# A change to a kernel

A Trainium2 kernel in raw Bass. Each change is traced through the code before it is run; then its result is given, and at the end why.

## The inputs

From the reference program:

~~~python
kernel_name = 'mk_conv_seq_d2_conv_nchw96_r2_13c71b'
~~~

The reference program's inputs, by name, type and shape:

~~~text
x: float32 [16, 48, 32, 32]
L0_conv_fc1_w: float32 [48, 48]
L0_conv_fc1_b: float32 [48]
L0_conv_fc1_s: float32 [48]
L0_conv_fc1_t: float32 [48]
L0_conv_ew: float32 [96, 96]
L0_conv_eb: float32 [96]
L0_conv_es: float32 [96]
L0_conv_et: float32 [96]
L0_conv_fc2_w: float32 [48, 96]
L0_conv_fc2_b: float32 [48]
L0_conv_fc2_s: float32 [48]
L0_conv_fc2_t: float32 [48]
L1_conv_w_f: float32 [192, 96, 3, 3]
L1_conv_b_f: float32 [192]
L1_conv_w_b: float32 [192, 96, 3, 3]
L1_conv_b_b: float32 [192]
L1_conv_w_proj: float32 [48, 96]
L1_conv_gamma: float32 [48]
L1_conv_beta: float32 [48]
~~~

## The kernel

This version passes the check below. Parts that the changes do not touch are left out, as marked.

~~~python
from contextlib import ExitStack
import concourse.bass as bass
from concourse import mybir
F32 = mybir.dt.float32
F32R = mybir.dt.float32r
U16 = mybir.dt.uint16
BF16 = mybir.dt.bfloat16
ALU = mybir.AluOpType
ACT = mybir.ActivationFunctionType
AX_X = mybir.AxisListType.X
P = 128
B, C, H, W = 16, 48, 32, 32
O = 2 * C
WS = 8
NODES = WS * WS
K = 9
KN = K - 1
PAIRS = B // 2
WROWS = H // WS
GROUPS = WROWS * PAIRS
WIN = 2 * (W // WS)
GN = WIN * NODES
HG = GN // 2
CHUNK = 512
CHUNKS = GROUPS * HG // CHUNK
HALF = 64
TOP = HALF + C
E9 = NODES * K
E8 = NODES * KN
Q = WIN // 2
SLOT = (W + 1) * B + 2
TAPS = 3
BX = B // 2
NX = BX * W
EPS = 1e-5
LOWEST = -3.0e38
def split(t):
# ... lines 38 to 45 stand in the diff
    with ExitStack() as ctx:
        def sem(name):
            return ctx.enter_context(nc.semaphore(name))
# ... lines 49 to 58 stand in the diff
            a = sb_in(s01)
            jcol_sb = a("jcol_sb", [P, 1], F32)
            we_hi = a("we_hi", [P, 3, O], F32R)
            we_lo = a("we_lo", [P, 3, O], F32R)
# ... lines 63 to 82 stand in the diff
                ib = a("ib", [P, 2, Q, E8], U16)
                with ExitStack() as s1w:
                    before_onehot = sb_in(s1w)
                    id_raw = before_onehot("id_raw", [P, E9], F32)
                    we_raw = before_onehot("we_raw", [P, 2, O], F32)
                    we_mul = before_onehot("we_mul", [P, O], F32)
                    we_add = before_onehot("we_add", [P, 2, O], F32)
                    we = before_onehot("we", [P, 3, O], F32)
# ... lines 91 to 97 stand in the diff
                idx = a("idx", [P, 2, Q, KN], U16)
                gel = a("gel", [O, 2, 2, E8], F32)
                selfg = a("selfg", [O, 2, GN], F32)
                hmax = a("hmax", [O, 2, GN], F32)
                ident = a("ident", [P, E8], F32R)
                minus = a("minus", [P, P], F32R)
                mask_l = a("mask_l", [NODES, 2, NODES], BF16)
                mask_r = a("mask_r", [NODES, Q, NODES], BF16)
        with ExitStack() as s2:
            a = sb_in(s2)
            wp_sb = a("wp_sb", [O, HALF], F32)
# ... lines 109 to 117 left out
            wl_hi = a("wl_hi", [P, 2, 2, TAPS, TOP], F32R)
            wl_lo = a("wl_lo", [P, 2, 2, TAPS, TOP], F32R)
            h2 = a("h2", [C, 2, 2, NX], F32)
# ... lines 121 to 128 left out
            y_sb = a("y_sb", [P, H // 2, B * W], F32)
        pz = ctx.enter_context(nc.psum_tensor("pz", [P, 4, 512], F32))
        p_edge = ctx.enter_context(nc.psum_tensor("p_edge", [P, 2, 512], F32))
        p_keys = ctx.enter_context(nc.psum_tensor("p_keys", [P, 512], F32))
# ... lines 133 to 144 stand in the diff
            wl_loaded wl_scaled wl_split scan_init gates tanh_if tanh_go cells cell_parts tanh_c
            h2_ready h_hi h_lo hist0 hist1 consts2 wp_ready hp_loaded0 hp_loaded1 y_mm y_kept y_stats
            fold comb_mm stat x1r_pads x1r_loaded relus summed outs""".split()
        S = {n: sem(n) for n in names}
        block = ctx.enter_context(nc.Block())
        def reg(v, lo, n):
            return slice(v + lo, v + lo + n) if isinstance(v, int) else bass.ds(v + lo, n)
        def later(v, n=1):
            return not isinstance(v, int) or v >= n
        def nth(j, b, k):
            return j * 2 + (b + k), (b + k) % 2, j + (b + k) // 2
        def exists(g):
            return not isinstance(g, int) or 0 <= g < GROUPS
# ... lines 158 to 168 left out
        def one_row(t, i):
            return t[:, reg(i, 0, 1)].rearrange("p o n -> p (o n)")
        def chunks(engine, chunk):
            def three(j):
                for k in (1, 2, 3):
                    chunk(j * 3 + k, k % 3, j + k // 3)
            chunk(0, 0, 0)
            three(0)
            with engine.Fori(1, CHUNKS // 3 - 1) as j:
                three(j)
            three(CHUNKS // 3 - 1)
        def slots(t, g):
            wr, p = g // PAIRS, g % PAIRS
            return t[HALF:TOP, reg(wr * WS, 0, WS), 0:(W + 1) * B] \
                .rearrange("c r (h n) -> c h r n", h=2)[:, :, :, reg(p * (W + 1), 1, W)]
        def by_row(t):
            return t.rearrange("c (h r w) -> c h r w", h=2, w=W)
        def h_rows(t, row, x):
            at = (W + 1) * BX * x + 1
            return t[0:C, reg(row, 0, 1), at:at + (W + 1) * BX] \
# ... lines 189 to 244 stand in the diff
                for s in range(2):
                    sp.dma_start(ib[HALF * s:HALF * s + HALF, b],
                                 idx_d[reg(g, 0, 1)].rearrange("o (t s) n k -> s o t (n k)", s=2)[s]
                                 .to_broadcast([HALF, Q, E8])).then_inc(S["idx_here"], 16)
            def store_x1(g, b, n):
                sp.wait_ge(S["x1_sum"], g + 1)
                wr = g // PAIRS
                p = g % PAIRS
                for h in range(2):
                    dst = x1_d[reg(wr * WS, 0, WS), :, reg(p, h * PAIRS, 1)]
# ... lines 255 to 283 stand in the diff
                sp.dma_start(wl_raw[:], wl).then_inc(S["wl_loaded"], 16)
# ... lines 285 to 291 stand in the diff
            store_x1(GROUPS - 2, 0, GROUPS // 2 - 1)
            store_x1(GROUPS - 1, 1, GROUPS // 2 - 1)
            for b in range(2):
                sp.wait_ge(S[f"x1_stored{b}"], 32 * (GROUPS // 2))
# ... lines 296 to 298 left out
            def store_h(s, x):
                sp.wait_ge(S["h2_ready"], s * 4 + (2 * x + 2))
                for d, row in ((0, s), (1, s * -1 + (H - 1))):
                    dst = hist_d[reg(row, 0, 1), d, :, BX * x:BX * x + BX].rearrange("o c b w -> (o c) (b w)")
                    sp.dma_start(dst, h2[:, x, d]).then_inc(S[f"hist{x}"], 16)
# ... lines 304 to 340 left out
            with sp.Fori(0, H // 8) as j:
                sp.wait_ge(S["summed"], j * 4 + 4)
                for q in range(2):
                    sp.dma_start(out[q, :, reg(j * 4, 0, 4)], y_sb[HALF * q:HALF * q + C, reg(j * 4, 0, 4)]) \
# ... lines 345 to 347 left out
        def _(pe):
            pe.wait_ge(S["consts0"], 48)
            def norms(c, b, first=False, last=False):
                pe.wait_ge(S["y_sq_ready"], c + 1)
# ... lines 352 to 359 stand in the diff
                    .then_inc(S["fc1_done"], 1)
                if later(c):
                    norms(c - 1, (b - 1) % 3, first=(c == 1))
            pe.wait_ge(S["x_in0"], 16)
# ... lines 364 to 373 stand in the diff
                          mask_r[:].rearrange("p t n -> p (t n)"), start=True, stop=False, skip_group_check=True)
                for w in range(WIN):
                    lo, at = NODES * w, NODES * (w // 2)
                    mm = pe.matmul(p_keys[HALF * (w % 2):HALF * (w % 2) + HALF, at:at + NODES],
                                   kl[0:C + 1, b, lo:lo + NODES], kr[0:C + 1, b, lo:lo + NODES],
# ... lines 379 to 393 stand in the diff
                pe.wait_ge(S["ab_high"], g + 1)
                for k in range(2):
                    mm = pe.matmul(p_edge[:, k, 0:4 * O], minus[:],
                                   ab_hi[:, b, 2 * k:2 * k + 2].rearrange("p q a o -> p (q a o)"),
                                   start=False, stop=True, skip_group_check=True)
                mm.then_inc(S["edge_rest"], 1)
            def own(g, b, n):
# ... lines 401 to 410 stand in the diff
                    pe.wait_ge(S["ab_low"], g + 1)
                pe.wait_ge(S["onehots"], g * 2 + (t // 2 + 1))
                if t > 1 or later(g):
                    pe.wait_ge(S["gelus"], g * 4 + (t - 1))
                for n, (part, which, moving) in enumerate(((ab_hi, 1, onehot[:, b, t]), (ab_lo, 1, onehot[:, b, t]),
                                                           (ab_hi, 0, ident[:]), (ab_lo, 0, ident[:]))):
                    for s in range(2):
                        rows = slice(HALF * s, HALF * s + HALF)
                        mm = pe.matmul(pz[0:O, 2 * (t % 2) + s, :], part[rows, b, t, which], moving[rows],
                                       start=(n == 0), stop=(n == 3))
                mm.then_inc(S["z_done"], 1)
            def fc2(g, b, n):
                pe.wait_ge(S["self_maxed"], g + 1)
                pe.wait_ge(S["self_gel"], GROUPS if isinstance(g, int) and g + 3 > GROUPS else g + 3)
                pe.matmul(p_out[HALF:TOP, :], w2_sb[:, :], hmax[:, b], start=True, stop=True) \
                    .then_inc(S["fc2_done"], 1)
            def turn(j, b):
                def on(k, stage):
                    if exists(nth(j, b, k)[0]):
                        stage(*nth(j, b, k))
                g = nth(j, b, 0)[0]
                gather(g, 0, b)
                on(1, edges_rest)
                on(1, own)
                gather(g, 1, b)
                on(-1, fc2)
                gather(g, 2, b)
# ... lines 438 to 452 stand in the diff
            pe.wait_ge(S["wl_split"], 2)
            def gates(s, x):
                for m in range(2):
                    if later(s):
                        pe.wait_ge(S["tanh_go" if m else "tanh_if"], s * 8 + (4 * x - 4))
                    for d in range(2):
                        if m == 0 and later(s):
                            pe.wait_ge(S["h_hi"], s * 4 + (2 * x + d - 3))
                        row = s if d == 0 else s * -1 + (H - 1)
                        o = pz[0:TOP, 2 * x + m, NX * d:NX * d + NX]
                        n = 0
                        for src, wgt in ((xh_hi, wl_hi), (xh_hi, wl_lo), (xh_lo, wl_hi)):
                            if n == 6 and m == 0 and later(s):
                                pe.wait_ge(S["h_lo"], s * 4 + (2 * x + d - 3))
                            for t in range(TAPS):
                                at = (W + 1) * BX * x + t
                                rhs = src[0:TOP, reg(row, 0, 1), at:at + (W + 1) * BX] \
                                    .rearrange("p o (b w) -> p (o b) w", w=W + 1)[:, :, 0:W]
                                mm = pe.matmul(o, wgt[0:TOP, d, m, t], rhs, start=(n == 0), stop=(n == 8))
                                n += 1
                    mm.then_inc(S["gates"], 1)
            def project(i, b, n):
# ... lines 475 to 477 left out
                for q in range(2):
                    mm = pe.matmul(p_y[b][HALF * q:HALF * q + HALF, :], wp_sb[:, :], hp[:, b, q],
                                   start=True, stop=True)
                mm.then_inc(S["y_mm"], 1)
# ... lines 482 to 505 left out
            for q in range(2):
                mm = pe.matmul(p_comb[:, 4 * q:4 * q + 2], comb_sb[:, q], mv[:, :], start=True, stop=True)
            mm.then_inc(S["comb_mm"], 1)
        @block.scalar
        def _(act):
            act.wait_ge(S["t1_ready"], 2)
            act.activation(t1_root[:], col1_sb[:, 1:2], ACT.Sqrt, scale=0.0).then_inc(S["table_here"], 1)
# ... lines 513 to 521 stand in the diff
            chunks(act, chunk)
# ... lines 523 to 529 stand in the diff
                    act.wait_ge(S["z_done"], g * 4 - 4)
                act.activation(ab_hi[:, b].rearrange("p (k q) a o -> p k (q a o)", k=2), p_edge[:, :, 0:4 * O],
                               ACT.Copy).then_inc(S["ab_high"], 1)
            def ab_low(g, b, n):
                act.wait_ge(S["edge_rest"], g + 1)
                act.activation(ab_lo[:, b].rearrange("p (k q) a o -> p k (q a o)", k=2), p_edge[:, :, 0:4 * O],
                               ACT.Copy).then_inc(S["ab_low"], 1)
            def self_gelu(g, b, n):
                act.wait_ge(S["self_mm"], g + 1)
                if later(g, 2):
                    act.wait_ge(S["self_maxed"], g - 1)
                act.activation(selfg[:, b], p_out[0:O, :], ACT.Gelu).then_inc(S["self_gel"], 1)
            def gelu(g, t):
                act.wait_ge(S["z_done"], g * 4 + (t + 1))
                if t >= 2 or later(g):
                    act.wait_ge(S["maxed"], g * 4 + (t - 1))
                act.activation(gel[:, t % 2], pz[0:O, 2 * (t % 2):2 * (t % 2) + 2, :], ACT.Gelu) \
                    .then_inc(S["gelus"], 1)
            def fc2_out(g, b, n):
# ... lines 549 to 555 stand in the diff
                act.activation(slots(xh_hi, g), by_row(kl[HALF:TOP, b]), ACT.Copy).then_inc(S["x1_hi"], 1)
            def turn(j, b):
                def on(k, stage):
                    if exists(nth(j, b, k)[0]):
                        stage(*nth(j, b, k))
                g = nth(j, b, 0)[0]
# ... lines 562 to 564 left out
                gelu(g, 1)
                on(-2, x1_high)
                gelu(g, 2)
# ... lines 568 to 574 stand in the diff
            ab_high(1, 1, 0)
            turns(act, turn)
            x1_high(GROUPS - 2, 0, GROUPS // 2 - 1)
            fc2_out(GROUPS - 1, 1, GROUPS // 2 - 1)
            x1_high(GROUPS - 1, 1, GROUPS // 2 - 1)
            act.wait_ge(S["scan_init"], 4)
            def tanh_gate(s, x, m, d, dst, at):
                act.activation(dst[HALF * d:HALF * d + C, x],
                               pz[at:at + C, 2 * x + m, NX * d:NX * d + NX], ACT.Tanh) \
                    .then_inc(S["tanh_go" if m else "tanh_if"], 1)
            def gate_i(s, x):
                act.wait_ge(S["gates"], s * 4 + (2 * x + 1))
                if later(s):
# ... lines 588 to 601 left out
            def keep(i, b):
                act.wait_ge(S["y_mm"], i + 1)
                act.activation(one_row(y_sb, i), p_y[b], ACT.Copy).then_inc(S["y_kept"], 1)
            def step(s, b, projects=False):
                for x in range(2):
                    gates_g_o(s, x)
                    act.wait_ge(S["cells"], s * 2 + (x + 1))
                    act.activation(tc[0:TOP, x], c2[0:TOP, x], ACT.Tanh, scale=0.5).then_inc(S["tanh_c"], 1)
# ... lines 610 to 641 left out
            act.wait_ge(S["stat"], 8)
            with act.Fori(0, H // 2) as i:
                act.activation(one_row(y_sb, i), one_row(y_sb, i), ACT.Relu, bias=st[:, 7:8],
# ... lines 645 to 691 stand in the diff
        def _(dve):
            dve.wait_ge(S["consts0"], 48)
            dve.tensor_tensor(t1[:, 0:1], col1_sb[:, 0:1], col1_sb[:, 1:2], ALU.mult).then_inc(S["t1_ready"], 1)
            dve.wait_ge(S["t1_ready"], 1)
# ... lines 696 to 733 stand in the diff
            dve.tensor_scalar(mask_l[:], by_use[:, 0:2], LOWEST, None, ALU.mult).then_inc(S["masks_set"], 1)
            dve.tensor_copy(mask_r[:], by_use[:, 0:Q]).then_inc(S["masks_set"], 1)
            for s in range(2):
                for q in range(2):
# ... lines 738 to 743 stand in the diff
                if part == 0:
                    dve.wait_ge(S["keys_done"], g + 1)
                    passed(dve, "dve_passed")
# ... lines 747 to 751 left out
                if later(n):
# ... lines 753 to 768 left out
            def maxima(g, b, n, t):
# ... lines 770 to 772 left out
                dst = hmax[:, b, HG * (t // 2):HG * (t // 2) + HG] \
# ... lines 774 to 776 left out
            def scan_weights(part):
                if part == 0:
                    dve.wait_ge(S["wl_loaded"], 16)
                    n = 0
                    for aps in ([wl_raw[:, d, 0] for d in range(2)],
                                [wl_raw[:, d, 1, :, HALF:TOP] for d in range(2)],
                                [wl_raw[0:C, d] for d in range(2)]):
                        for ap in aps:
                            dve.tensor_scalar(ap, ap, 0.5, None, ALU.mult).then_inc(S["wl_scaled"], 1)
# ... lines 786 to 793 left out
            def turn(j, b):
                now = nth(j, b, 0)
                last = not exists(nth(j, b, 1)[0])
                def on(k, stage, *part):
                    if exists(nth(j, b, k)[0]):
                        stage(*nth(j, b, k), *part)
# ... lines 800 to 805 left out
                maxima(*now, 2)
                maxima(*now, 3)
                self_max(*now)
# ... lines 809 to 818 stand in the diff
                topk(2, 0, 1, part)
            turns(dve, turn)
            for b in range(2):
                dve.wait_ge(S[f"x1_stored{b}"], 32 * (GROUPS // 2))
            dve.wait_ge(S["x1_split"], GROUPS)
# ... lines 824 to 826 left out
            def cell(s, x, last=False):
                dve.wait_ge(S["tanh_if"], s * 8 + (4 * x + 4))
                if later(s):
                    dve.wait_ge(S["cells"], s * 2 + (x - 1))
                dve.scalar_tensor_tensor(cu[0:TOP, x], tf[0:TOP, x], 1.0, c2[0:TOP, x], ALU.add, ALU.mult)
                dve.wait_ge(S["tanh_go"], s * 8 + (4 * x + 2))
                dve.scalar_tensor_tensor(cv[0:TOP, x], ti[0:TOP, x], 1.0, tg[0:TOP, x], ALU.add, ALU.mult) \
# ... lines 834 to 840 left out
                for d in range(2):
                    at = HALF * d
                    dve.scalar_tensor_tensor(h2[:, x, d], to[at:at + C, x], 1.0, tc[at:at + C, x],
                                             ALU.add, ALU.mult).then_inc(S["h2_ready"], 1)
                if last:
                    return
                for d, row in ((0, s + 1), (1, s * -1 + (H - 2))):
                    dve.wait_ge(S["h_hi"], s * 4 + (2 * x + d + 1))
                    dve.tensor_tensor(h_rows(xh_lo, row, x), h2[:, x, d].rearrange("p (b w) -> p b w", w=W),
                                      h_rows(xh_hi, row, x).bitcast(F32), ALU.subtract).then_inc(S["h_lo"], 1)
            def stats(i):
                dve.wait_ge(S["y_kept"], i + 1)
                dve.bn_stats(one_row(bst, i), one_row(y_sb, i)).then_inc(S["y_stats"], 1)
# ... lines 854 to 863 left out
            dve.tensor_scalar(wp_sb[:], wp_sb[:], 0.5, None, ALU.mult).then_inc(S["wp_ready"], 1)
# ... lines 865 to 883 left out
            dve.tensor_scalar(st[:, 2:3], st[:, 1:2], EPS, None, ALU.add).then_inc(ST, 1)
            dve.wait_ge(ST, 4)
            dve.reciprocal(st[:, 4:5], st[:, 3:4]).then_inc(ST, 1)
            dve.wait_ge(ST, 5)
            dve.tensor_tensor(st[:, 5:6], st[:, 4:5], gb_sb[:, 0:1], ALU.mult).then_inc(ST, 1)
            dve.wait_ge(ST, 6)
            dve.tensor_tensor(st[:, 6:7], st[:, 5:6], p_comb[:, 0:1], ALU.mult).then_inc(ST, 1)
            dve.wait_ge(ST, 7)
            dve.tensor_tensor(st[:, 7:8], gb_sb[:, 1:2], st[:, 6:7], ALU.subtract).then_inc(ST, 1)
            dve.wait_ge(S["x1r_loaded"], 16 * (H // 2 + 4))
            with dve.Fori(0, H // 4) as j:
                dve.wait_ge(S["relus"], j * 2 + 2)
                for k in range(2):
                    row = one_row(y_sb, j * 2 + k)[0:TOP]
                    dve.tensor_tensor(row, row, one_row(x1r, j * 2 + k)[0:TOP], ALU.add).then_inc(S["summed"], 1)
def kernel(**inputs):
# ... lines 900 to 922 left out
    wedge = z((P, 2, O), np.float32)
    wedge[0:C] = wedge[HALF:TOP] = ewt.transpose(1, 0, 2)
    wedge[TOP, 0] = f["L0_conv_eb"]
    edge_shift = z((P, 2, O), np.float32)
    edge_shift[TOP, 0] = f["L0_conv_et"]
    ident9 = np.repeat(np.eye(NODES, dtype=np.float32), K, axis=1)
    w2 = np.ascontiguousarray(f["L0_conv_fc2_w"].T)
    wl = z((P, 2, 2, TAPS, TOP), np.float32)
    for d, (wn, bn) in enumerate((("L1_conv_w_f", "L1_conv_b_f"), ("L1_conv_w_b", "L1_conv_b_b"))):
        mid = f[wn][:, :, 1, :].reshape(4, C, 2, C, TAPS)
        for gate in range(4):
            m, at = gate // 2, HALF * (gate % 2)
# ... lines 935 to 947 left out
    arrays = dict(xs=xs, xrow=xrow, w1=w1, ones_sel=ones_sel, col1=col1, jcol=jcol, wedge=wedge,
                  edge_scale=f["L0_conv_es"], edge_shift=edge_shift, ident9=ident9, w2=w2, col2=col2,
# ... lines 950 to 959 left out
~~~

## The check

Each version is built for the chip and then run in the instruction-level simulator with its race detector on. The run must end, and the outputs must be finite and agree with the reference within bounds. A version can fail by a data race, a semaphore race, a deadlock, NaN or inf, wrong values, a read of memory that it has not written, or a refusal by the build. The simulator fills memory that was never written with NaN and refuses most reads of bytes that still belong to an earlier tile.

## Change 1, to the kernel above

~~~diff
--- before.py
+++ after.py
@@ -38,8 +38,8 @@
     return t.rearrange("p (h n) -> p h n", h=2)
 def build(nc, xs, xrow, w1, ones_sel, col1, jcol, wedge, edge_scale, edge_shift, ident9, w2, col2,
           wl, wp, gb, comb, out):
-    y_d = nc.dram_tensor("y_d", [2, C, 3, GROUPS * HG], F32, kind="Internal").ap()
-    nr_d = nc.dram_tensor("nr_d", [3, CHUNKS, 2, 2, HG], F32, kind="Internal").ap()
+    y_d = nc.dram_tensor("y_d", [2, 2, C, GROUPS * HG], F32, kind="Internal").ap()
+    xn_d = nc.dram_tensor("xn_d", [2, C + 1, GROUPS * HG], F32, kind="Internal").ap()
     idx_d = nc.dram_tensor("idx_d", [GROUPS, WIN, NODES, KN], U16, kind="Internal").ap()
     x1_d = nc.dram_tensor("x1_d", [H, C, B, W], F32, kind="Internal").ap()
     hist_d = nc.dram_tensor("hist_d", [H, 2, C, B, W], F32, kind="Internal").ap()
@@ -49,10 +49,29 @@
         def sb_in(stack):
             return lambda name, shape, dt: stack.enter_context(nc.sbuf_tensor(name, shape, dt))
         sb = sb_in(ctx)
+        with ExitStack() as sx:
+            a = sb_in(sx)
+            a("before_stage_a", [P, H // 4, SLOT], F32)
+            x_in = a("x_in", [P, CHUNKS, CHUNK], F32)
+            y3 = a("y3", [P, 3, 2, CHUNK], F32R)
         xh_hi = sb("xh_hi", [P, H, SLOT], F32R)
         with ExitStack() as sx:
             before_middle = sb_in(sx)("before_middle", [P, H // 4, SLOT], F32)
             middle = sb_in(sx)("middle", [P, H // 2, SLOT], F32)
+        with ExitStack() as sx:
+            a = sb_in(sx)
+            a("before_norms", [P, H // 4, SLOT], F32)
+            w1_sb = a("w1_sb", [P, P], F32)
+            sel_sb = a("sel_sb", [P, CHUNKS, 2 * CHUNKS], F32)
+            col1_sb = a("col1_sb", [P, 3], F32)
+            t1 = a("t1", [P, 2], F32)
+            t1_root = a("t1_root", [P, 1], F32)
+            y_sq = a("y_sq", [P, 3, CHUNK], F32)
+            nrm = a("nrm", [2 * CHUNKS, CHUNK], F32)
+            nmax = a("nmax", [2 * CHUNKS, CHUNK], F32)
+            nunit = a("nunit", [2 * CHUNKS, CHUNK], F32)
+            nrows = a("nrows", [2 * CHUNKS, 2, CHUNK], F32)
+            pick = a("pick", [2 * CHUNKS, 2 * CHUNKS, HALF], F32)
         x1r = middle[:, :, 0:B * W]
         xh_lo = sb("xh_lo", [P, H, SLOT], F32R)
         with ExitStack() as s01:
@@ -63,20 +82,6 @@
             w2_sb = a("w2_sb", [O, C], F32)
             col2_sb = a("col2_sb", [P, 3], F32)
             t2 = a("t2", [P, 2], F32)
-            with ExitStack() as s0:
-                a = sb_in(s0)
-                x_in = a("x_in", [P, CHUNKS, CHUNK], F32)
-                w1_sb = a("w1_sb", [P, P], F32)
-                sel_sb = a("sel_sb", [P, CHUNKS, 2 * CHUNKS], F32)
-                col1_sb = a("col1_sb", [P, 3], F32)
-                t1 = a("t1", [P, 2], F32)
-                t1_root = a("t1_root", [P, 1], F32)
-                y3 = a("y3", [P, 3, 3, CHUNK], F32R)
-                y_sq = a("y_sq", [P, 3, CHUNK], F32)
-                nrm = a("nrm", [2 * CHUNKS, CHUNK], F32)
-                nmax = a("nmax", [2 * CHUNKS, CHUNK], F32)
-                nunit = a("nunit", [2 * CHUNKS, CHUNK], F32)
-                nrows = a("nrows", [2 * CHUNKS, 3, CHUNK], F32)
             with ExitStack() as s1:
                 a = sb_in(s1)
                 y_hl = a("y_hl", [P, 2, GN], F32R)
@@ -91,7 +96,7 @@
                 onehot = a("onehot", [P, 2, Q, E8], F32R)
                 kl = a("kl", [P, 2, GN], F32)
                 kr = a("kr", [P, 2, GN], F32)
-                side = a("side", [P, 2, GN], F32)
+                side = a("side", [P, GN], F32)
                 ab_hi = a("ab_hi", [P, 2, Q, 2, O], F32R)
                 ab_lo = a("ab_lo", [P, 2, Q, 2, O], F32R)
                 val8 = a("val8", [P, Q, KN], F32)
@@ -133,12 +138,13 @@
         p_out = ctx.enter_context(nc.psum_tensor("p_out", [P, 512], F32))
         p_fc1 = (p_edge[:, 0], p_edge[:, 1], p_out[:, :])
         p_nrm = p_keys
+        p_inv = [pz[:, n] for n in range(4)]
         p_y = (p_edge[:, 0], p_edge[:, 1])
         p_comb = p_keys
-        names = """consts0 consts1 x_in0 x_in1 x_in2 t1_ready table_here fc1_done y_ready y_sq_ready nrm_done
-            y_hi_ready y_split y_stored0 y_stored1 y_stored2 nrm_ready norm_parts nrows_ready nrows_stored
-            zeros_set pads_set own_loaded edge_parts edge_w masks_set
-            y_loaded0 y_loaded1 x_loaded0 x_loaded1 xres_loaded0 xres_loaded1 xn_ready keys_done
+        names = """consts0 consts1 x_in0 x_in1 x_in2 x_in3 x_in4 t1_ready table_here fc1_done y_ready y_sq_ready nrm_done
+            y_hi_ready y_split y_stored0 y_stored1 y_stored2 nrm_ready norm_parts nrows_ready pick_set inv_mm xn_done
+            xn_stored0 xn_stored1 xn_stored2 zeros_set pads_set own_loaded edge_parts edge_w masks_set
+            y_loaded0 y_loaded1 x_loaded0 x_loaded1 xres_loaded0 xres_loaded1 keys_done
             topk_parts topk_done idx_stored0 idx_stored1 idx_here onehots edge_mm edge_rest ab_high ab_low
             self_mm self_gel z_done gelus maxed self_maxed fc2_done z2_ready x1_sum x1_hi x1_split
             x1_stored0 x1_stored1 sp_passed dve_passed
@@ -189,56 +195,58 @@
                 .rearrange("p o (b w) -> p (o b) w", w=W + 1)[:, :, 0:W]
         @block.sync
         def _(sp):
-            parts = (0, 1, 4, CHUNKS)
+            parts = (0, 1, 2, 4, 8, CHUNKS)
             sp.dma_start(w1_sb[:], w1).then_inc(S["consts0"], 16)
-            for k in range(3):
+            for k in range(5):
                 sp.dma_start(x_in[0:TOP, parts[k]:parts[k + 1]], xs[:, parts[k]:parts[k + 1]]) \
                     .then_inc(S[f"x_in{k}"], 16)
                 if k == 0:
                     sp.dma_start(col1_sb[:], col1).then_inc(S["consts0"], 16)
                     sp.dma_start(sel_sb[:], ones_sel).then_inc(S["consts0"], 16)
+            for s in range(2):
+                sp.dma_start(id_raw[HALF * s:HALF * s + HALF], ident9).then_inc(S["own_loaded"], 16)
+            for dst, src in ((we_raw, wedge), (we_add, edge_shift)):
+                sp.dma_start(dst[0:C], src[0:C]).then_inc(S["consts1"], 16)
+                sp.dma_start(dst[C:O + 1], src[HALF:TOP + 1]).then_inc(S["consts1"], 16)
+            sp.dma_start(we_mul[:], edge_scale.rearrange("(o n) -> o n", o=1).to_broadcast([P, O])) \
+                .then_inc(S["consts1"], 16)
             sp.dma_start(jcol_sb[:], jcol).then_inc(S["consts1"], 16)
             sp.dma_start(w2_sb[:], w2).then_inc(S["consts1"], 16)
             sp.dma_start(col2_sb[:], col2).then_inc(S["consts1"], 16)
             def store_y(c, b, n):
                 sp.wait_ge(S["y_split"], c + 1)
                 for h in range(2):
-                    sp.dma_start(y_d[h, :, :, reg(c * CHUNK, 0, CHUNK)],
+                    sp.dma_start(y_d[h, :, :, reg(c * CHUNK, 0, CHUNK)].rearrange("q c n -> c q n"),
                                  y3[HALF * h:HALF * h + C, b].bitcast(F32)).then_inc(S[f"y_stored{b}"], 16)
             chunks(sp, store_y)
-            sp.wait_ge(S["fc1_done"], CHUNKS)
-            for b, uses in enumerate((6, 5, 5)):
-                sp.wait_ge(S[f"y_stored{b}"], 32 * uses)
-            sp.wait_ge(S["pads_set"], 2)
+            def store_xn(c):
+                sp.wait_ge(S["xn_done"], c + 1)
+                for h in range(2):
+                    sp.dma_start(xn_d[h, 0:C, c * CHUNK:c * CHUNK + CHUNK], x_in[HALF * h:HALF * h + C, c]) \
+                        .then_inc(S[f"xn_stored{min(c, 2)}"], 16)
             def load_y(g, b, n):
                 if later(g, 2):
                     sp.wait_ge(S["self_mm"], g - 1)
-                for form, at in ((1, 0), (2, HALF)):
-                    sp.dma_start(split(y_hl[at:at + C, b].bitcast(F32)),
-                                 y_d[:, :, form, reg(g * HG, 0, HG)].rearrange("h c n -> c h n")) \
-                        .then_inc(S[f"y_loaded{b}"], 16)
-            def load_whole(g, b):
-                sp.dma_start(split(kl[0:C, b]), y_d[:, :, 0, reg(g * HG, 0, HG)].rearrange("h c n -> c h n")) \
-                    .then_inc(S[f"x_loaded{b}"], 16)
-            def load_norms(b, n):
-                for q, dst in ((0, side[0:C, b]), (1, kl[C:C + 1, b]), (2, kr[C:C + 1, b])):
-                    src = nr_d[q, reg(n, 0, 1), :, b]
-                    if q == 0:
-                        src = src.to_broadcast([C, 2, HG])
-                    sp.dma_start(split(dst), src).then_inc(S[f"x_loaded{b}"], 16)
-            def load_x(g, b, n):
-                sp.wait_ge(S["keys_done"], g - 1)
-                load_whole(g, b)
-                load_norms(b, n)
+                sp.dma_start(split(y_hl[0:O, b].bitcast(F32)),
+                             y_d[:, :, :, reg(g * HG, 0, HG)].rearrange("h q c n -> (q c) h n")) \
+                    .then_inc(S[f"y_loaded{b}"], 16)
+            def load_keys(g, b, n):
+                if later(g, 2):
+                    sp.wait_ge(S["keys_done"], g - 1)
+                for dst, rows in ((kl, C), (kr, C + 1)):
+                    sp.dma_start(split(dst[0:rows, b]),
+                                 xn_d[:, 0:rows, reg(g * HG, 0, HG)].rearrange("h c n -> c h n")) \
+                        .then_inc(S[f"x_loaded{b}"], 16)
             def load_xres(g, b, n):
                 if later(g, 2):
                     sp.wait_ge(S["x1_sum"], g - 1)
                 sp.dma_start(kr[HALF:TOP, b], xrow[:, reg(g, 0, 1)].rearrange("c o n -> c (o n)")) \
                     .then_inc(S[f"xres_loaded{b}"], 16)
-            def pass_idx(g, b, n):
+            def store_idx(g, b, n):
                 sp.wait_ge(S["topk_done"], g + 1)
                 sp.dma_start(idx_d[reg(g, 0, 1)].rearrange("o (t s) n k -> (o s n) t k", s=2), idx[:, b]) \
                     .then_inc(S[f"idx_stored{b}"], 16)
+            def spread_idx(g, b, n):
                 sp.wait_ge(S[f"idx_stored{b}"], n * 16 + 16)
                 if later(g, 2):
                     sp.wait_ge(S["onehots"], g * 2 - 2)
@@ -255,29 +263,38 @@
                     sp.dma_start(dst.rearrange("r c o w -> c (r o) w"),
                                  kl[HALF:TOP, b].rearrange("c (h r w) -> c h r w", h=2, w=W)[:, h]) \
                         .then_inc(S[f"x1_stored{b}"], 16)
-            for s in range(2):
-                sp.dma_start(id_raw[HALF * s:HALF * s + HALF], ident9).then_inc(S["own_loaded"], 16)
-            sp.dma_start(we_raw[:], wedge).then_inc(S["consts1"], 16)
-            sp.dma_start(we_mul[:], edge_scale.rearrange("(o n) -> o n", o=1).to_broadcast([P, O])) \
-                .then_inc(S["consts1"], 16)
-            sp.dma_start(we_add[:], edge_shift).then_inc(S["consts1"], 16)
-            load_whole(0, 0)
+            for b, uses in enumerate((6, 5, 5)):
+                sp.wait_ge(S[f"y_stored{b}"], 32 * uses)
+            sp.wait_ge(S["pads_set"], 3)
             load_y(0, 0, 0)
-            sp.wait_ge(S["nrows_ready"], 3)
-            sp.dma_start(nr_d.rearrange("q c h g n -> (c h) q (g n)"), nrows[:]).then_inc(S["nrows_stored"], 16)
-            load_whole(1, 1)
             load_y(1, 1, 0)
-            sp.wait_ge(S["nrows_stored"], 16)
-            for g in range(2):
-                load_norms(g, 0)
-            load_x(2, 0, 1)
-            pass_idx(0, 0, 0)
-            load_x(3, 1, 1)
-            pass_idx(1, 1, 0)
-            load_x(4, 0, 2)
+            sp.wait_ge(S["nrows_ready"], 2)
+            for h in range(2):
+                sp.dma_start(xn_d[h, C:C + 1].rearrange("o (c n) -> (o c) n", n=CHUNK), nrows[h::2, 1]) \
+                    .then_inc(S["xn_stored0"], 16)
+            store_xn(0)
+            store_xn(1)
+            sp.wait_ge(S["xn_stored0"], 64)
+            load_keys(0, 0, 0)
+            load_keys(1, 1, 0)
+            sp.wait_ge(S["xn_stored1"], 32)
+            load_keys(2, 0, 1)
+            load_keys(3, 1, 1)
+            for c in range(2, 8):
+                store_xn(c)
+            store_idx(0, 0, 0)
+            store_xn(8)
+            spread_idx(0, 0, 0)
+            store_idx(1, 1, 0)
+            store_xn(9)
+            spread_idx(1, 1, 0)
+            for c in range(10, CHUNKS):
+                store_xn(c)
+            sp.wait_ge(S["xn_stored2"], 32 * (CHUNKS - 2))
             load_y(2, 0, 1)
-            load_x(5, 1, 2)
-            pass_idx(2, 0, 1)
+            store_idx(2, 0, 1)
+            load_keys(4, 0, 2)
+            spread_idx(2, 0, 1)
             def load_scan_weights():
                 sp.wait_ge(S["self_mm"], GROUPS)
                 sp.wait_ge(S["onehots"], 2 * GROUPS)
@@ -285,7 +302,8 @@
             def turn(j, b):
                 if isinstance(j, int) and nth(j, b, 0)[0] == GROUPS - 1:
                     load_scan_weights()
-                for k, stage in ((-2, store_x1), (0, load_xres), (3, load_y), (3, pass_idx), (6, load_x)):
+                for k, stage in ((5, load_keys), (3, load_y), (-2, store_x1), (0, load_xres), (3, store_idx),
+                                 (3, spread_idx)):
                     if exists(nth(j, b, k)[0]):
                         stage(*nth(j, b, k))
             turns(sp, turn)
@@ -352,8 +370,8 @@
                 pe.matmul(p_nrm[0:2 * CHUNKS, :], sel_sb[:, c], y_sq[:, b], start=first, stop=last) \
                     .then_inc(S["nrm_done"], 1)
             def chunk(c, b, n):
-                if c in (1, 3):
-                    pe.wait_ge(S[f"x_in{1 + c // 3}"], 16)
+                if c in (1, 2, 4, 8):
+                    pe.wait_ge(S[f"x_in{1 + (1, 2, 4, 8).index(c)}"], 16)
                 if later(n):
                     pe.wait_ge(S["y_sq_ready"], c - 2)
                 pe.matmul(p_fc1[b], w1_sb[0:TOP, :], one_row(x_in, c)[0:TOP], start=True, stop=True) \
@@ -364,10 +382,14 @@
             for c in range(CHUNKS):
                 chunk(c, c % 3, c // 3)
             norms(CHUNKS - 1, (CHUNKS - 1) % 3, last=True)
-            pe.wait_ge(S["edge_w"], 2)
-            pe.wait_ge(S["nrm_ready"], 1)
+            def inverse(c):
+                if later(c, 4):
+                    pe.wait_ge(S["xn_done"], c - 3)
+                pe.matmul(p_inv[c % 4], pick[:, 2 * c:2 * c + 2].rearrange("p h n -> p (h n)"), nrows[:, 0],
+                          start=True, stop=True) \
+                    .then_inc(S["inv_mm"], 1)
             def keys(g, b, n):
-                pe.wait_ge(S["xn_ready"], g + 1)
+                pe.wait_ge(S[f"x_loaded{b}"], n * 32 + 32)
                 if later(g):
                     pe.wait_ge(S["topk_done"], g)
                 pe.matmul(p_keys[:, 0:Q * NODES], mask_l[:].rearrange("p s n -> p (s n)"),
@@ -379,15 +401,15 @@
                                    start=False, stop=True, skip_group_check=True)
                 mm.then_inc(S["keys_done"], 1)
             def edges(g, b, n):
-                pe.wait_ge(S[f"y_loaded{b}"], n * 32 + 32)
+                pe.wait_ge(S[f"y_loaded{b}"], n * 16 + 16)
                 if later(g):
                     pe.wait_ge(S["ab_low"], g)
                 for t in range(Q):
-                    lhs = y_hl[:, b, 2 * NODES * t:2 * NODES * t + 2 * NODES]
+                    lhs = y_hl[0:O + 1, b, 2 * NODES * t:2 * NODES * t + 2 * NODES]
                     o = p_edge[:, t // 2, 2 * O * (t % 2):2 * O * (t % 2) + 2 * O]
-                    pe.matmul(o, lhs, we_hi[:, 0:2].rearrange("p a o -> p (a o)"), start=(t % 2 == 0), stop=False,
+                    pe.matmul(o, lhs, we_hi[0:O + 1, 0:2].rearrange("p a o -> p (a o)"), start=(t % 2 == 0), stop=False,
                               skip_group_check=True)
-                    mm = pe.matmul(o, lhs, we_lo[:, 0:2].rearrange("p a o -> p (a o)"), start=False, stop=True,
+                    mm = pe.matmul(o, lhs, we_lo[0:O + 1, 0:2].rearrange("p a o -> p (a o)"), start=False, stop=True,
                                    skip_group_check=True)
                 mm.then_inc(S["edge_mm"], 1)
             def edges_rest(g, b, n):
@@ -401,10 +423,10 @@
                 if later(g, 3):
                     pe.wait_ge(S["z2_ready"], g - 2)
                 for h in range(2):
-                    rhs = y_hl[:, b, HG * h:HG * h + HG].rearrange("p (w r c) -> p r w c", r=WS, c=WS)
+                    rhs = y_hl[0:O + 1, b, HG * h:HG * h + HG].rearrange("p (w r c) -> p r w c", r=WS, c=WS)
                     o = p_out[0:O, HG * h:HG * h + HG]
-                    pe.matmul(o, we_hi[:, 2], rhs, start=True, stop=False)
-                    mm = pe.matmul(o, we_lo[:, 2], rhs, start=False, stop=True)
+                    pe.matmul(o, we_hi[0:O + 1, 2], rhs, start=True, stop=False)
+                    mm = pe.matmul(o, we_lo[0:O + 1, 2], rhs, start=False, stop=True)
                 mm.then_inc(S["self_mm"], 1)
             def gather(g, t, b):
                 if t == 0:
@@ -438,15 +460,26 @@
                 on(2, edges)
                 gather(g, 3, b)
                 on(4, keys)
+            pe.wait_ge(S["y_split"], CHUNKS)
+            pe.wait_ge(S["edge_w"], 2)
+            edges(0, 0, 0)
             pe.wait_ge(S["masks_set"], 7)
-            keys(0, 0, 0)
-            edges(0, 0, 0)
-            keys(1, 1, 0)
-            own(0, 0, 0)
             edges_rest(0, 0, 0)
             edges(1, 1, 0)
+            pe.wait_ge(S["nrows_ready"], 1)
+            pe.wait_ge(S["pick_set"], 1)
+            for c in range(6):
+                inverse(c)
+            keys(0, 0, 0)
+            for c in range(6, 8):
+                inverse(c)
+            keys(1, 1, 0)
+            for c in range(8, CHUNKS):
+                inverse(c)
+            own(0, 0, 0)
             keys(2, 0, 1)
             keys(3, 1, 1)
+            pe.wait_ge(S["xn_done"], CHUNKS)
             turns(pe, turn)
             fc2(GROUPS - 1, 1, GROUPS // 2 - 1)
             pe.wait_ge(S["x1_split"], GROUPS)
@@ -513,9 +546,8 @@
             def chunk(c, b, n):
                 act.wait_ge(S["fc1_done"], c + 1)
                 if later(n):
-                    act.wait_ge(S[f"y_stored{b}"], n * 32)
                     act.wait_ge(S["nrm_done"], c - 2)
-                act.activation(y3[:, b, 0].bitcast(F32), p_fc1[b], ACT.Identity, bias=t1[:, 1:2],
+                act.activation(one_row(x_in, c), p_fc1[b], ACT.Identity, bias=t1[:, 1:2],
                                scale=col1_sb[:, 1:2]).then_inc(S["y_ready"], 1)
                 act.activation(y_sq[:, b], p_fc1[b], ACT.Square, bias=t1[:, 1:2],
                                scale=col1_sb[:, 1:2]).then_inc(S["y_sq_ready"], 1)
@@ -523,7 +555,6 @@
             act.wait_ge(S["nrm_done"], CHUNKS)
             act.activation(nrm[:], p_nrm[0:2 * CHUNKS, :], ACT.Sqrt).then_inc(S["nrm_ready"], 1)
             act.wait_ge(S["edge_w"], 2)
-            act.wait_ge(S["nrows_stored"], 16)
             def ab_high(g, b, n):
                 act.wait_ge(S["edge_mm"], g + 1)
                 if later(g, 2):
@@ -549,7 +580,7 @@
                 act.wait_ge(S["fc2_done"], g + 1)
                 if later(g):
                     act.wait_ge(S["x1_sum"], g)
-                act.activation(side[HALF:TOP, 0], p_out[HALF:TOP, :], ACT.Identity, bias=t2[HALF:TOP, 1:2],
+                act.activation(side[HALF:TOP], p_out[HALF:TOP, :], ACT.Identity, bias=t2[HALF:TOP, 1:2],
                                scale=col2_sb[HALF:TOP, 1:2]).then_inc(S["z2_ready"], 1)
             def x1_high(g, b, n):
                 act.wait_ge(S["x1_sum"], g + 1)
@@ -568,7 +599,6 @@
                 on(-1, fc2_out)
                 gelu(g, 3)
                 on(2, ab_high)
-            act.wait_ge(S["zeros_set"], 10)
             ab_high(0, 0, 0)
             ab_low(0, 0, 0)
             self_gelu(0, 0, 0)
@@ -645,47 +675,71 @@
                                scale=st[:, 5:6]).then_inc(S["relus"], 1)
         @block.gpsimd
         def _(pool):
-            pool.memset(xh_hi[32:HALF].bitcast(F32), 1.0).then_inc(S["zeros_set"], 1)
-            pool.memset(xh_lo[32:HALF].bitcast(F32), 0.0).then_inc(S["zeros_set"], 1)
-            pool.wait_ge(S["zeros_set"], 2)
-            for t in (xh_hi, xh_lo):
-                pool.memset(t[0:HALF, :, 0:(W + 1) * B + 1:W + 1].bitcast(F32), 0.0).then_inc(S["zeros_set"], 1)
-                pool.memset(t[HALF:P, :, 0:(W + 1) * B + 1:W + 1].bitcast(F32), 0.0).then_inc(S["zeros_set"], 1)
-            pool.wait_ge(S["zeros_set"], 6)
-            for t in (xh_hi, xh_lo):
-                for row in (0, H - 1):
-                    pool.memset(t[0:C, row].bitcast(F32), 0.0).then_inc(S["zeros_set"], 1)
-            pool.wait_ge(S["zeros_set"], 10)
-            pool.wait_ge(S["fc1_done"], CHUNKS)
-            pool.memset(y_hl[32:HALF].bitcast(F32), 0.0).then_inc(S["pads_set"], 1)
-            pool.memset(y_hl[96:P].bitcast(F32), 1.0).then_inc(S["pads_set"], 1)
-            pool.wait_ge(S["pads_set"], 2)
-            pool.wait_ge(S["zeros_set"], 10)
-            def unit(g, b, n):
-                pool.wait_ge(S[f"x_loaded{b}"], n * 64 + 64)
-                pool.tensor_tensor(kr[0:C, b], kl[0:C, b], side[0:C, b], ALU.mult) \
-                    .then_inc(S["xn_ready"], 1)
+            pool.memset(y_hl[O:P].bitcast(F32), 1.0).then_inc(S["pads_set"], 1)
+            for b in range(2):
+                pool.memset(kl[32:HALF, b], 1.0).then_inc(S["pads_set"], 1)
+            pool.wait_ge(S["pads_set"], 3)
+            pool.wait_ge(S["own_loaded"], 32)
+            own = id_raw[0:2 * CHUNKS].rearrange("p (n k) -> p n k", k=K)
+            pool.tensor_copy(pick[:], own[:, 0:2 * CHUNKS, 0:1].to_broadcast([2 * CHUNKS, 2 * CHUNKS, HALF])) \
+                .then_inc(S["pick_set"], 1)
+            pool.wait_ge(S["pick_set"], 1)
+            pool.wait_ge(S["consts1"], 8 * 16)
+            EP = S["edge_parts"]
+            pool.tensor_tensor(we[:, 0], we_raw[:, 0], we_raw[:, 1], ALU.subtract).then_inc(EP, 1)
+            pool.tensor_tensor(we[:, 1], we_raw[:, 1], we_mul[:], ALU.mult).then_inc(EP, 1)
+            pool.tensor_tensor(we[:, 2], we_raw[:, 0], we_mul[:], ALU.mult).then_inc(EP, 1)
+            pool.tensor_tensor(t2[HALF:TOP, 0:1], col2_sb[HALF:TOP, 0:1], col2_sb[HALF:TOP, 1:2], ALU.mult) \
+                .then_inc(EP, 1)
+            pool.wait_ge(EP, 4)
+            pool.tensor_tensor(we[:, 0], we[:, 0], we_mul[:], ALU.mult).then_inc(EP, 1)
+            pool.tensor_tensor(t2[HALF:TOP, 1:2], t2[HALF:TOP, 0:1], col2_sb[HALF:TOP, 2:3], ALU.add) \
+                .then_inc(EP, 1)
+            pool.wait_ge(EP, 6)
+            pool.tensor_tensor(we[:, 0:2], we[:, 0:2], we_add[:], ALU.add).then_inc(EP, 1)
+            pool.tensor_tensor(we[:, 2], we[:, 2], we_add[:, 0], ALU.add).then_inc(EP, 1)
+            pool.wait_ge(EP, 8)
+            pool.tensor_copy(we_hi[:], we[:]).then_inc(S["edge_w"], 1)
+            pool.wait_ge(S["edge_w"], 1)
+            pool.tensor_tensor(we_lo[:], we[:], we_hi[:].bitcast(F32), ALU.subtract).then_inc(S["edge_w"], 1)
+            def pads(first, n):
+                rows = slice(first, first + n)
+                inner = xh_hi[32:HALF, rows, 0:(W + 1) * B].rearrange("p r (b w) -> p r b w", w=W + 1)
+                pool.memset(inner[:, :, :, 1:W + 1].bitcast(F32), 1.0).then_inc(S["zeros_set"], 1)
+                pool.memset(xh_lo[32:HALF, rows].bitcast(F32), 0.0).then_inc(S["zeros_set"], 1)
+                for t, part in ((xh_hi, slice(0, HALF)), (xh_hi, slice(HALF, P)), (xh_lo, slice(0, 32)),
+                                (xh_lo, slice(HALF, P))):
+                    pool.memset(t[part, rows, 0:(W + 1) * B + 1:W + 1].bitcast(F32), 0.0) \
+                        .then_inc(S["zeros_set"], 1)
             def residual(g, b, n):
                 pool.wait_ge(S["z2_ready"], g + 1)
                 pool.wait_ge(S[f"xres_loaded{b}"], n * 16 + 16)
                 if later(n):
                     pool.wait_ge(S[f"x1_stored{b}"], n * 32)
-                pool.tensor_tensor(kl[HALF:TOP, b], side[HALF:TOP, 0], kr[HALF:TOP, b], ALU.add) \
+                pool.tensor_tensor(kl[HALF:TOP, b], side[HALF:TOP], kr[HALF:TOP, b], ALU.add) \
                     .then_inc(S["x1_sum"], 1)
             def x1_low(g, b, n):
                 pool.wait_ge(S["x1_hi"], g + 1)
                 pool.tensor_tensor(slots(xh_lo, g), by_row(kl[HALF:TOP, b]), slots(xh_hi, g).bitcast(F32),
                                    ALU.subtract).then_inc(S["x1_split"], 1)
             def turn(j, b):
-                for k, stage in ((5, unit), (-2, x1_low), (-1, residual)):
+                for k, stage in ((-2, x1_low), (-1, residual)):
                     if exists(nth(j, b, k)[0]):
                         stage(*nth(j, b, k))
-            for g in range(5):
-                unit(g, g % 2, g // 2)
+                g = nth(j, b, 0)[0]
+                if isinstance(g, int) and g >= GROUPS - 6:
+                    pads(*((0, 6), (6, 6), (12, 5), (17, 5), (22, 5), (27, 5))[g - GROUPS + 6])
+            pool.wait_ge(S["xn_stored0"], 64)
+            pool.wait_ge(S["xn_stored1"], 32)
+            pool.wait_ge(S["xn_stored2"], 32 * (CHUNKS - 2))
             turns(pool, turn)
             x1_low(GROUPS - 2, 0, GROUPS // 2 - 1)
             residual(GROUPS - 1, 1, GROUPS // 2 - 1)
             x1_low(GROUPS - 1, 1, GROUPS // 2 - 1)
+            pool.wait_ge(S["zeros_set"], 36)
+            for t in (xh_hi, xh_lo):
+                for row in (0, H - 1):
+                    pool.memset(t[0:C, row].bitcast(F32), 0.0).then_inc(S["zeros_set"], 1)
             pool.wait_ge(S["gates"], 4 * (3 * H // 4 + 1))
             pool.memset(x1r[32:HALF], 0.0).then_inc(S["x1r_pads"], 1)
         @block.vector
@@ -696,38 +750,13 @@
             dve.tensor_tensor(t1[:, 1:2], t1[:, 0:1], col1_sb[:, 2:3], ALU.add).then_inc(S["t1_ready"], 1)
             def chunk(c, b, n):
                 dve.wait_ge(S["y_ready"], c + 1)
-                dve.tensor_copy(y3[:, b, 1], y3[:, b, 0].bitcast(F32)).then_inc(S["y_hi_ready"], 1)
+                if later(n):
+                    dve.wait_ge(S[f"y_stored{b}"], n * 32)
+                dve.tensor_copy(y3[:, b, 0], one_row(x_in, c)).then_inc(S["y_hi_ready"], 1)
                 dve.wait_ge(S["y_hi_ready"], c + 1)
-                dve.tensor_tensor(y3[:, b, 2], y3[:, b, 0].bitcast(F32), y3[:, b, 1].bitcast(F32), ALU.subtract) \
+                dve.tensor_tensor(y3[:, b, 1], one_row(x_in, c), y3[:, b, 0].bitcast(F32), ALU.subtract) \
                     .then_inc(S["y_split"], 1)
-            chunks(dve, chunk)
-            dve.wait_ge(S["nrm_ready"], 1)
-            dve.tensor_scalar(nmax[:], nrm[:], 1e-12, None, ALU.max).then_inc(S["norm_parts"], 1)
-            dve.tensor_scalar(nunit[:], nrm[:], 1e12, 1.0, ALU.mult, ALU.min).then_inc(S["norm_parts"], 1)
-            dve.wait_ge(S["norm_parts"], 2)
-            dve.reciprocal(nrows[:, 0], nmax[:]).then_inc(S["nrows_ready"], 1)
-            dve.tensor_scalar(nrows[:, 1], nmax[:], -0.5, None, ALU.mult).then_inc(S["nrows_ready"], 1)
-            dve.tensor_tensor(nrows[:, 2], nunit[:], nunit[:], ALU.mult).then_inc(S["nrows_ready"], 1)
-            dve.wait_ge(S["consts1"], 6 * 16)
-            EP = S["edge_parts"]
-            dve.tensor_tensor(we[:, 0], we_raw[:, 0], we_raw[:, 1], ALU.subtract).then_inc(EP, 1)
-            dve.tensor_tensor(we[:, 1], we_raw[:, 1], we_mul[:], ALU.mult).then_inc(EP, 1)
-            dve.tensor_tensor(we[:, 2], we_raw[:, 0], we_mul[:], ALU.mult).then_inc(EP, 1)
-            dve.tensor_tensor(t2[HALF:TOP, 0:1], col2_sb[HALF:TOP, 0:1], col2_sb[HALF:TOP, 1:2], ALU.mult) \
-                .then_inc(EP, 1)
-            dve.wait_ge(EP, 4)
-            dve.tensor_tensor(we[:, 0], we[:, 0], we_mul[:], ALU.mult).then_inc(EP, 1)
-            dve.tensor_tensor(t2[HALF:TOP, 1:2], t2[HALF:TOP, 0:1], col2_sb[HALF:TOP, 2:3], ALU.add) \
-                .then_inc(EP, 1)
-            dve.wait_ge(EP, 6)
-            dve.tensor_tensor(we[:, 0:2], we[:, 0:2], we_add[:], ALU.add).then_inc(EP, 1)
-            dve.tensor_tensor(we[:, 2], we[:, 2], we_add[:, 0], ALU.add).then_inc(EP, 1)
-            dve.wait_ge(EP, 8)
-            dve.tensor_copy(we_hi[:], we[:]).then_inc(S["edge_w"], 1)
-            dve.wait_ge(S["edge_w"], 1)
-            dve.tensor_tensor(we_lo[:], we[:], we_hi[:].bitcast(F32), ALU.subtract).then_inc(S["edge_w"], 1)
             dve.wait_ge(S["own_loaded"], 32)
-            dve.wait_ge(S["nrows_stored"], 16)
             own = id_raw[:].rearrange("p (n k) -> p n k", k=K)
             dve.tensor_copy(ident[:].rearrange("p (n k) -> p n k", k=KN), own[:, :, 0:KN]).then_inc(S["masks_set"], 1)
             by_use = own[0:NODES].rearrange("p n k -> p k n")
@@ -738,6 +767,17 @@
                     rows = slice(HALF * s, HALF * s + HALF)
                     dve.tensor_scalar(minus[rows, NODES * q:NODES * q + NODES], own[rows, :, q],
                                       -1.0 if s == q else 0.0, None, ALU.mult).then_inc(S["masks_set"], 1)
+            chunks(dve, chunk)
+            dve.wait_ge(S["nrm_ready"], 1)
+            dve.tensor_scalar(nmax[:], nrm[:], 1e-12, None, ALU.max).then_inc(S["norm_parts"], 1)
+            dve.tensor_scalar(nunit[:], nrm[:], 1e12, 1.0, ALU.mult, ALU.min).then_inc(S["norm_parts"], 1)
+            dve.wait_ge(S["norm_parts"], 2)
+            dve.reciprocal(nrows[:, 0], nmax[:]).then_inc(S["nrows_ready"], 1)
+            dve.scalar_tensor_tensor(nrows[:, 1], nunit[:], -0.5, nunit[:], ALU.mult, ALU.mult) \
+                .then_inc(S["nrows_ready"], 1)
+            def normed(c):
+                dve.wait_ge(S["inv_mm"], c + 1)
+                dve.tensor_tensor(x_in[:, c], x_in[:, c], p_inv[c % 4], ALU.mult).then_inc(S["xn_done"], 1)
             TP = S["topk_parts"]
             keys_of = [p_keys[:, NODES * t:NODES * t + NODES] for t in range(Q)]
             def topk(g, b, n, part):
@@ -809,10 +849,16 @@
                 if last:
                     for part in range(3):
                         scan_weights(part)
+            for c in range(10):
+                normed(c)
             for part in range(2):
                 topk(0, 0, 0, part)
+            for c in range(10, 12):
+                normed(c)
             for part in range(2):
                 topk(1, 1, 0, part)
+            for c in range(12, CHUNKS):
+                normed(c)
             for half in range(2):
                 one_hot(0, 0, 0, half)
             for part in range(2):
~~~

### Trace

1. The diff, hunk by hunk.
 - `y_d` becomes `[2, 2, C, 8192]`; `nr_d` goes; `xn_d` `[2, C + 1, 8192]` is new.
 - `x_in` and `y3` move under `xh_hi`; the norm tiles and new `pick` move under `xh_lo`; `side` shrinks.
 - Semaphores: `x_in3`, `x_in4`, `pick_set`, `inv_mm`, `xn_done` and `xn_stored0..2` are added; `xn_ready` and `nrows_stored` go.
 - SP: five `x_in` loads; `we_raw` and `we_add` in row pieces; `store_xn`, `load_keys`, and `pass_idx` split in two.
 - PE: `inverse` into the four `pz` banks, edge matmuls on rows 0:97, new prologue.
 - ACT: writes `x_in` in place; waits on `nrows_stored` and `zeros_set` go.
 - Pool: new pads, `pick`, all the edge-weight arithmetic, `pads` in the last six turns, border memsets at the end.
 - DVE: masks come earlier; `normed(c)` is interleaved with `topk`.

2. Aliased space. `SLOT` = 33*16+2 = 530, so `xh_hi` is 67,840 bytes per partition. `before_stage_a` is 16,960, `x_in` 32,768 and `y3` 12,288: 62,016 in all, inside `xh_hi`. Under `xh_lo`, 16,960 is followed by about 27,160 bytes, also inside. Are these overwritten early? `x1_high` for g = 0..7 writes rows 0..7, exactly the guard. Rows 8 on come at g = 8, and Pool passes `pool.wait_ge(S["xn_stored2"], 32 * (CHUNKS - 2))` before its turns and hence before any `x1_sum`. That closes the reuse.

3. Chunk stage. DVE writes `y3[:, b, 0]` after `y_stored{b}` reaches n*32, and `y3[:, b, 1]` after `y_hi_ready`. ACT writes all P rows of `x_in[:, c]` after `fc1_done` c+1, so PE has finished reading that chunk. `x_in` waits at c = 1, 2, 4, 8 match parts (0, 1, 2, 4, 8, 16). Closed.

4. DRAM keys. `xn_stored0` gets 2*16 from the norm row and 32 from `store_xn(0)`: 64, as waited. `xn_stored1` gets 32; `xn_stored2` gets 14*32. Groups 0 and 1 use columns 0..511 (chunk 0), groups 2 and 3 chunk 1. `kl` row 48 is 1.0 from the memset over 32:64, and the load of `kl[0:C]` follows `pads_set` 3. `kr` row 48 comes from `xn_d` row C. Closed.

5. Edge weights. The loads are `sp.dma_start(dst[0:C], src[0:C])` and `sp.dma_start(dst[C:O + 1], src[HALF:TOP + 1])`, giving rows 0..47 and 48..96. The second source is rows 64..112, 49 rows, so shapes agree. `consts1` counts 2+2+1+3 = 8 DMAs, matching `8 * 16`. Which rows does Pool read? `pool.tensor_tensor(we[:, 0], we_raw[:, 0], we_raw[:, 1], ALU.subtract)` takes all 128 partitions. Who writes rows 97..127 of `we_raw`?

6. No memset names `we_raw` or `we_add`, and Pool's three pad memsets touch `y_hl` and `kl`. Could an alias have filled those bytes? `id_raw` is 2,304 bytes, then 768+384+768+1,152: 5,376 in all. They lie under `onehot` (2*4*512*4 = 16,384 bytes), whose first use is `one_hot(0, ...)`, after these reads. The stage-a tiles lie in `xh_hi` and `xh_lo`, elsewhere. So rows 97..127 of `we_raw` are never written before the subtract, and `we_add` has the same gap. The old code loaded `we_raw[:]` and `we_add[:]` whole.

7. Does it matter that those rows are unused? PE now takes `we_hi[0:O + 1, ...]`, so no output depends on them. The check, however, counts this read of unwritten memory as a failure, and the read occurs on every schedule, as soon as `pick_set` and `consts1` are met. `we_raw` rows 97..127 still hold the NaN fill at that read.

8. `pick` itself: `own[:, 0:32, 0:1]` broadcast to `[32, 32, 64]`, source rows 0..31 of `id_raw`, all loaded after `own_loaded` 32. The `inverse` operand has 128 columns over 32 rows, against `nrows[:, 0]` with N = 512: one bank, legal. PSUM is 4+2+1+1 = 8 banks. Closed.

9. The PE and DVE prologues. PE issues `inverse` 0..5, `keys(0)`, `inverse` 6 and 7, `keys(1)`, `inverse` 8..15. `keys(1)` has `pe.wait_ge(S["topk_done"], g)` with g = 1. DVE runs `for c in range(10): normed(c)` before `topk(0, 0, 0, part)`. Trip c = 8 waits for `inv_mm` 9.
 - `inv_mm` is 8 once `inverse(7)` completes. The ninth increment is `inverse(8)`, behind `keys(1)`.
 - `keys(1)` needs `topk_done` 1; the increment lines of `topk` are left out, but SP's `store_idx` waits `topk_done` g+1 per group, so it counts finished groups. Group 0's `topk` stands behind `normed(9)` on DVE.
 - PE waits for DVE and DVE for PE: a second fault, a deadlock.

10. Is step 6's read earlier than that? Pool reaches the edge arithmetic after `pads_set`, `own_loaded`, `pick_set` and `consts1`, all fed by initial DMAs and memsets. DVE can stop at c = 8 only after PE's `edges(0)`, which follows `pe.wait_ge(S["edge_w"], 2)`; `edge_w` is incremented by Pool after the `we` arithmetic. So the unwritten read strictly precedes the deadlock.

11. Scan start. Pool zeroes rows 0 and H-1 of `xh_hi[0:C]` and `xh_lo[0:C]` after `x1_low(31)`, bringing `zeros_set` from 36 to 40. PE waits `x1_split` 32 and `wl_split` 2, then `gates(0, x)` reads row 0 of `xh_hi[0:TOP]`. No changed line outside Pool waits on `zeros_set`, and an untouched line could ask at most the old total of 10, which `pads` meets. That is a race, but behind the deadlock.

12. `pads` columns: inner 1..32 of each slot, pad columns 0, 33, ..., 528. Column 529 of `xh_hi` rows 32:64 stays unwritten, but the rhs at x = 1, t = 2 ends at 266+231+31 = 528. The columns are closed.

13. Ranking. The first fault met, on every schedule, is Pool's read of rows 97..127 of `we_raw`. The PE/DVE cycle at `inverse(8)` against `topk(0)` comes later. The race on border row 0 is last. The forecast is a failure by a read of never-written memory, with the deadlock as the chief alternative.

Verdict before the run: it reads memory that it has not written, or goes out of bounds (chance of passing: 2 in 100).

### Result

The version read memory that it had not written, or went out of bounds.

~~~text
RuntimeError: Attempt to read data for sbuf tensor we_raw (id: 34) accessed memory that's partially uninitialized
~~~

## Why change 1 failed

Another version passed the same check. Against the failing version (the hunks that bear on the fault; 4 others are left out):

~~~diff
--- before.py
+++ after.py
@@ -471,10 +471,10 @@
             for c in range(6):
                 inverse(c)
             keys(0, 0, 0)
-            for c in range(6, 8):
+            for c in range(6, 12):
                 inverse(c)
             keys(1, 1, 0)
-            for c in range(8, CHUNKS):
+            for c in range(12, CHUNKS):
                 inverse(c)
             own(0, 0, 0)
             keys(2, 0, 1)
@@ -483,6 +483,7 @@
             turns(pe, turn)
             fc2(GROUPS - 1, 1, GROUPS // 2 - 1)
             pe.wait_ge(S["x1_split"], GROUPS)
+            pe.wait_ge(S["zeros_set"], 40)
             pe.wait_ge(S["wl_split"], 2)
             def gates(s, x):
                 for m in range(2):
@@ -686,29 +688,30 @@
             pool.wait_ge(S["pick_set"], 1)
             pool.wait_ge(S["consts1"], 8 * 16)
             EP = S["edge_parts"]
-            pool.tensor_tensor(we[:, 0], we_raw[:, 0], we_raw[:, 1], ALU.subtract).then_inc(EP, 1)
-            pool.tensor_tensor(we[:, 1], we_raw[:, 1], we_mul[:], ALU.mult).then_inc(EP, 1)
-            pool.tensor_tensor(we[:, 2], we_raw[:, 0], we_mul[:], ALU.mult).then_inc(EP, 1)
-            pool.tensor_tensor(t2[HALF:TOP, 0:1], col2_sb[HALF:TOP, 0:1], col2_sb[HALF:TOP, 1:2], ALU.mult) \
-                .then_inc(EP, 1)
+            pool.tensor_tensor(we[0:O + 1, 0], we_raw[0:O + 1, 0], we_raw[0:O + 1, 1], ALU.subtract).then_inc(EP, 1)
+            pool.tensor_tensor(we[0:O + 1, 1], we_raw[0:O + 1, 1], we_mul[0:O + 1], ALU.mult).then_inc(EP, 1)
+            pool.tensor_tensor(we[0:O + 1, 2], we_raw[0:O + 1, 0], we_mul[0:O + 1], ALU.mult).then_inc(EP, 1)
+            pool.wait_ge(EP, 3)
+            pool.tensor_tensor(we[0:O + 1, 0], we[0:O + 1, 0], we_mul[0:O + 1], ALU.mult).then_inc(EP, 1)
             pool.wait_ge(EP, 4)
-            pool.tensor_tensor(we[:, 0], we[:, 0], we_mul[:], ALU.mult).then_inc(EP, 1)
-            pool.tensor_tensor(t2[HALF:TOP, 1:2], t2[HALF:TOP, 0:1], col2_sb[HALF:TOP, 2:3], ALU.add) \
-                .then_inc(EP, 1)
+            pool.tensor_tensor(we[0:O + 1, 0:2], we[0:O + 1, 0:2], we_add[0:O + 1], ALU.add).then_inc(EP, 1)
+            pool.tensor_tensor(we[0:O + 1, 2], we[0:O + 1, 2], we_add[0:O + 1, 0], ALU.add).then_inc(EP, 1)
             pool.wait_ge(EP, 6)
-            pool.tensor_tensor(we[:, 0:2], we[:, 0:2], we_add[:], ALU.add).then_inc(EP, 1)
-            pool.tensor_tensor(we[:, 2], we[:, 2], we_add[:, 0], ALU.add).then_inc(EP, 1)
-            pool.wait_ge(EP, 8)
-            pool.tensor_copy(we_hi[:], we[:]).then_inc(S["edge_w"], 1)
+            pool.tensor_copy(we_hi[0:O + 1], we[0:O + 1]).then_inc(S["edge_w"], 1)
             pool.wait_ge(S["edge_w"], 1)
-            pool.tensor_tensor(we_lo[:], we[:], we_hi[:].bitcast(F32), ALU.subtract).then_inc(S["edge_w"], 1)
-            def pads(first, n):
-                rows = slice(first, first + n)
+            pool.tensor_tensor(we_lo[0:O + 1], we[0:O + 1], we_hi[0:O + 1].bitcast(F32), ALU.subtract).then_inc(S["edge_w"], 1)
+            def pads(k):
+                rows = slice(*((0, 6), (6, 12), (12, 17), (17, 22), (22, 27), (27, H))[k])
+                set_ = 6 * k
+                if k:
+                    pool.wait_ge(S["zeros_set"], set_)
                 inner = xh_hi[32:HALF, rows, 0:(W + 1) * B].rearrange("p r (b w) -> p r b w", w=W + 1)
                 pool.memset(inner[:, :, :, 1:W + 1].bitcast(F32), 1.0).then_inc(S["zeros_set"], 1)
                 pool.memset(xh_lo[32:HALF, rows].bitcast(F32), 0.0).then_inc(S["zeros_set"], 1)
-                for t, part in ((xh_hi, slice(0, HALF)), (xh_hi, slice(HALF, P)), (xh_lo, slice(0, 32)),
+                for t, part in ((xh_lo, slice(0, 32)), (xh_hi, slice(0, HALF)), (xh_hi, slice(HALF, P)),
                                 (xh_lo, slice(HALF, P))):
+                    set_ += 1
+                    pool.wait_ge(S["zeros_set"], set_ + 1)
                     pool.memset(t[part, rows, 0:(W + 1) * B + 1:W + 1].bitcast(F32), 0.0) \
                         .then_inc(S["zeros_set"], 1)
             def residual(g, b, n):
~~~

The message names `we_raw`, "partially uninitialized". The changed SP loads fill it in two pieces, `dst[0:C]` (rows 0..47) and `dst[C:O + 1]` (rows 48..96). The moved Pool code still reads every partition; the first such read, and likely the instruction refused, is `pool.tensor_tensor(we[:, 0], we_raw[:, 0], we_raw[:, 1], ALU.subtract)`. Rows 97..127, 31 of them, have no writer. Its waits, ending in `pool.wait_ge(S["consts1"], 8 * 16)`, order all the loads that exist, so no timing helps. `we_add` has the same gap.

In the passing kernel the DVE form of these lines was protected by `sp.dma_start(we_raw[:], wedge)` and the full load of `we_add`.

The repair cuts the edge-weight operands on Pool to `[0:O + 1]`, exactly the loaded rows. That cures the read rather than hiding it. The deciding rule is the check's own: a Pool `tensor_tensor` that reads memory not written fails.

For this fault only the checker objects. By the code the arithmetic is elementwise within a partition and PE takes `we_hi[0:O + 1, ...]` and `we_lo[0:O + 1, ...]`, so leftover bytes in rows 97..127 would reach no output. That is not run on a chip. The same version also holds a wait cycle that would be harmful, but the message does not report it.

The trace in hindsight. The forecast was right. Step 5 decided it by asking who writes rows 97..127, and step 6 found no writer. The result settles steps 5 to 7, and agrees with step 10's order.

The cycle of step 9 (not run) recounts: `keys(1)` waits for `topk_done` 1 while DVE's `normed(8)` waits for `inv_mm` 9, which stands behind `keys(1)`. The passing version lacks it, with `for c in range(6, 12)` before `keys(1)`. Its `topk_done` count was inferred from `store_idx`, the increments being left out. The border-row race of step 11 (not run) is also gone, by `pe.wait_ge(S["zeros_set"], 40)`; that step leaned on left-out lines for the other waits.

To carry over. When a load is narrowed from a whole tile to some of its partitions, compare its row range with the row range of every later operand on that tile, including rows whose results nobody uses.
